# A change to a kernel

A Trainium2 kernel in raw Bass. Each change is traced through the code before it is run; then its result is given, and at the end why.

## The inputs

From the reference program:

~~~python
kernel_name = 'mk_rec_standalone_d1_rec_r8_22a765'
~~~

The reference program's inputs, by name, type and shape:

~~~text
r_numeric_feats: float32 [1024, 13]
r_user_input: int32 [1024]
r_item_input: int32 [1024]
r_categorical_feats: int32 [1024, 26]
L0_rec_user_emb: float32 [12500, 64]
L0_rec_item_emb: float32 [12500, 64]
L0_rec_cat_tables: float32 [26, 1250, 64]
L0_rec_num_W: float32 [13, 64]
L0_rec_num_b: float32 [13, 64]
L0_rec_Wc: float32 [4, 2624, 2624]
L0_rec_bc: float32 [4, 2624]
L0_rec_W0: float32 [2624, 1024]
L0_rec_b0: float32 [1024]
L0_rec_Wh: float32 [3, 1024, 1024]
L0_rec_bh: float32 [3, 1024]
L0_rec_Wf: float32 [3648, 1]
L0_rec_bf: float32 [1]
~~~

## The kernel

This version passes the check below. Parts that the changes do not touch are left out, as marked.

~~~python
import concourse.bass as bass
from concourse import mybir
from contextlib import ExitStack
P = 128
BATCH, HALVES = 1024, 2
HB = BATCH // HALVES
EMB, N_NUM, N_CAT, VOCAB, N_ROWS = 64, 13, 26, 1250, 12500
D = (2 + N_NUM + N_CAT) * EMB
MLP = 1024
NT = 21
GW = 3 * P
TAIL = 20
CAT_TILES = list(range(12)) + [18]
# ... lines 14 to 19 stand in the diff
NF = N_CAT + 2
NUMW = N_NUM * EMB
# ... lines 22 to 76 stand in the diff
    f32, f32r, i32 = mybir.dt.float32, mybir.dt.float32r, mybir.dt.int32
    ALU, ACT, AX = mybir.AluOpType, mybir.ActivationFunctionType, mybir.AxisListType
    with ExitStack() as ctx:
        def sb(name, shape, dt=f32):
            return ctx.enter_context(nc.sbuf_tensor(name, shape, dt))
        def sem(name):
            return ctx.enter_context(nc.semaphore(name))
        X = sb("X", [P, 3, NT, HB])
        F = sb("F", [P, HALVES, HB])
        x_hi, x_lo = sb("x_hi", [P, 3, HB], f32r), sb("x_lo", [P, 3, HB], f32r)
# ... lines 87 to 96 stand in the diff
        fold_T = sb("fold_T", [32, 7, P])
# ... lines 98 to 104 stand in the diff
        u_at = NT * HB - 6 * NUMW
        u_c = late[:, u_at:u_at + 2 * NUMW].rearrange("p (t c) -> p t c", t=2)
        u_raw = late[:, u_at + 2 * NUMW:u_at + 4 * NUMW].rearrange("p (t c) -> p t c", t=2)
        u_prod = late[:, u_at + 4 * NUMW:u_at + 6 * NUMW].rearrange("p (t c) -> p t c", t=2)
        early = X[:, 1, :, :].rearrange("p t b -> p (t b)")
# ... lines 110 to 112 left out
        ps = ctx.enter_context(nc.psum_tensor("ps", [P, 8, HB], f32))
        s_const = sem("s_const")
        s_idx = sem("s_idx")
        s_idx_ok = sem("s_idx_ok")
        s_rows = [sem(f"s_rows{i}") for i in range(2)]
        s_a_mm = sem("s_a_mm")
# ... lines 119 to 126 stand in the diff
        s_hi = sem("s_hi")
# ... lines 128 to 133 stand in the diff
        s_dve = sem("s_dve")
# ... lines 135 to 152 stand in the diff
            return group_width(ph, g) if static(g) else GW
        def out_tiles(ph, g):
            return ph.widths[g] // P if static(g) else 3
# ... lines 156 to 201 stand in the diff
        def _(sp):
            sp.dma_start(idx[:], idx_in).then_inc(s_idx, 16)
            sp.dma_start(idx_c, idx_cst).then_inc(s_idx, 16)
            sp.dma_start(F[:], feats).then_inc(s_const, 16)
            sp.dma_start(fold_w, fold).then_inc(s_const, 16)
            sp.dma_start(fold_T[:], fold_t).then_inc(s_const, 16)
            sp.dma_start(col[:], cols).then_inc(s_const, 16)
# ... lines 209 to 225 stand in the diff
                        src = stream[bass.ds(at + q * (3 * P * w), P * n * w)]
# ... lines 227 to 258 stand in the diff
                                table, j = (user, item)[f], N_CAT + f
                            else:
# ... lines 261 to 321 stand in the diff
                            if t == "F":
                                src = F[:, ph.half, :]
# ... lines 324 to 338 stand in the diff
        def _(dve):
            chain = [0]
            def link(ins):
                chain[0] += 1
# ... lines 343 to 345 left out
            nc.vector.sem_inc(s_out_tile, OUT0)
# ... lines 347 to 349 left out
            link(nc.vector.tensor_tensor(idx_f[:, 2], idx_f[:, 0], idx_f[:, 1], ALU.add))
            link(nc.vector.scalar_tensor_tensor(idx_f[:, 0], idx_f[:, 2], 0.0, idx_c[:, 1], ALU.max, ALU.min))
            nc.vector.tensor_tensor(idx_ok[:], idx_f[:, 0], idx_c[:, 2], ALU.add).then_inc(s_idx_ok, 1)
            dve.wait_ge(s_const, 16 * N_CONST)
            num, wf, bc = (sml[:, k * EMB:(k + 1) * EMB] for k in range(3))
# ... lines 355 to 377 stand in the diff
                    nc.vector.tensor_scalar(tile(ph.dst[0], ph.dst[1] + t), z, bias(ph, t), 0.0, ALU.add, ALU.max
                                            ).then_inc(s_part, 1)
                elif ph.kind == "logit" and g == 4 and m == 2:
                    nc.vector.scalar_tensor_tensor(tmp[0:UW, m % 2], z[0:UW, :], beta[:, 0:1], F[0:UW, ph.half, :],
                                                   ALU.add, ALU.mult).then_inc(s_part, 1)
                else:
                    k = in_order(ph, t) if ph.kind == "logit" else t
                    nc.vector.scalar_tensor_tensor(tmp[:, m % 2], z, bias(ph, k), tile(ph.x0, k),
# ... lines 386 to 394 stand in the diff
                    return
                dve.wait_ge(s_out_tile, t + (ph.tile0 + OUT0))
                if ph.kind == "relu_logit":
                    nc.vector.scalar_tensor_tensor(acc[:], tile(ph.dst[0], ph.dst[1] + t), wf_h(t), acc[:],
                                                   ALU.mult, ALU.add).then_inc(s_out_tile, 1)
                elif g == 4 and m == 2:
                    nc.vector.tensor_tensor(acc[0:UW, :], tmp[0:UW, m % 2], acc[0:UW, :], ALU.add
                                            ).then_inc(s_out_tile, 1)
                else:
                    nc.vector.scalar_tensor_tensor(acc[:], tmp[:, m % 2], wf_x(in_order(ph, t)), acc[:],
                                                   ALU.mult, ALU.add).then_inc(s_out_tile, 1)
            def wf_h(t):
                return col[:, 4 * NT + 32 + t:4 * NT + 33 + t]
            def wf_x(t):
                return col[:, 4 * NT + 40 + t:4 * NT + 41 + t]
# ... lines 410 to 420 stand in the diff
                        link(nc.vector.memset(acc[:], 0.0))
                    def step(q, b, first):
                        s3 = 3 * ph.steps * g + 3 * q + 3 * ph.step0
# ... lines 424 to 435 stand in the diff
                                src = F[rows, ph.half, :]
# ... lines 437 to 462 stand in the diff
                    pe.wait_ge(s_a, c - 1)
                for i in range(7):
# ... lines 465 to 502 stand in the diff
                        tiles = ph.c_tiles if b == "C" else [0, 1, 2]
# ... lines 504 to 520 stand in the diff
    import numpy as np
    import concourse.bacc as bacc
    from concourse.bass_utils import run_bass_kernel_spmd as run
    v = {k.replace("L0_rec_", "").replace("r_", "", 1) if k.startswith("r_") else k.replace("L0_rec_", ""):
# ... lines 525 to 532 left out
    rows = feature_rows()
    allr = np.concatenate(rows)
    Wc, W0, Wh = v["Wc"], v["W0"], v["Wh"]
# ... lines 536 to 538 left out
    def put(ph, tiles):
        at = 0
        for g in range(len(ph.widths)):
            w = group_width(ph, g)
            cut = [t[:, at:at + w] for t in tiles]
            at += w
# ... lines 545 to 551 stand in the diff
            put(ph, reorder(W0, rows[:12] + rows[18:20], np.arange(MLP)))
        elif ph.name[0] == "H":
            put(ph, [Wh[int(ph.name[1])][P * k:P * (k + 1)] for k in range(8)])
        elif ph.name == "L3":
# ... lines 556 to 558 left out
    stream = np.concatenate(parts)
    assert stream.size == STREAM, (stream.size, STREAM)
    num = np.zeros((7 * P, A_COLS), f4)
    n0 = 2 * EMB
# ... lines 563 to 570 stand in the diff
    base = np.array([VOCAB * j for j in range(N_CAT)] + [0, 0], f4)
    idx_cst = np.ascontiguousarray(np.broadcast_to(np.stack([np.tile(x, 8) for x in (size, size - 1, base)]),
                                                   (P, 3, 8 * NF)))
    fold = np.zeros((P, 7, P), f4)
# ... lines 575 to 583 left out
    feats = np.zeros((P, BATCH), f4)
    for c in (0, 64):
        feats[c:c + N_NUM] = v["numeric_feats"].T
        feats[c + N_NUM:c + N_FOLD] = 1.0
# ... lines 588 to 594 stand in the diff
    cols[:, 4 * NT:4 * NT + 8] = v["b0"].reshape(8, P).T
    for i in range(3):
        cols[:, 4 * NT + 8 * (i + 1):4 * NT + 8 * (i + 2)] = v["bh"][i].reshape(8, P).T
    cols[:, 4 * NT + 32:4 * NT + 40] = wf[D:].reshape(8, P).T
# ... lines 599 to 601 left out
    small = np.zeros((P, 3 * EMB + 1 + P + NT * UW), f4)
# ... lines 603 to 623 left out
~~~

## The check

Each version is built for the chip and then run in the instruction-level simulator with its race detector on. The run must end, and the outputs must be finite and agree with the reference within bounds. A version can fail by a data race, a semaphore race, a deadlock, NaN or inf, wrong values, a read of memory that it has not written, or a refusal by the build. The simulator fills memory that was never written with NaN and refuses most reads of bytes that still belong to an earlier tile.

## Change 1, to the kernel above

~~~diff
--- before.py
+++ after.py
@@ -14,6 +14,7 @@
 UI_TILE = 19
 NUM_TILES = [12, 13, 14, 15, 16, 17, TAIL]
 GATHERED = CAT_TILES + [UI_TILE]
+GS = 3
 A_COLS = 7 * GW + MLP
 A_CHUNKS = 16
 A_CW = A_COLS // A_CHUNKS
@@ -22,55 +23,58 @@
 UW = 32
 N_FOLD = 2 * N_NUM + 1
 class Phase:
-    def __init__(self, name, n_ab, c_tiles, widths, looped, kind):
-        self.name, self.n_ab, self.c_tiles, self.widths = name, n_ab, c_tiles, widths
-        self.looped, self.kind = looped, kind
-        self.steps = 2 * n_ab + 1
+    def __init__(self, name, k0, n_ab, c_tiles, widths, looped, kind, paired):
+        self.name, self.k0, self.n_ab, self.c_tiles, self.widths = name, k0, n_ab, c_tiles, widths
+        self.looped, self.kind, self.paired = looped, kind, paired
+        self.steps = 2 * n_ab + (1 if c_tiles else 0)
         self.folded = "F" in c_tiles
-        self.stacked = len(c_tiles) == 3
+        self.dma = {"A": 1, "B": 1, "C": 2 if self.folded else 1}
 def make_plan():
-    full = [GW] * 7
-    mlp = [GW, GW, 2 * P]
+    full, mlp, last = [GW] * 7, [GW, GW, 2 * P], [GW] * 5
+    folded, plain, hidden = [18, 19, "F"], [18, 19, TAIL], [6, 7]
     plan, step, group, tile, part = [], 0, 0, 0, 0
     fills = {"A": 0, "B": 0, "C": 0}
+    stream = 0
     for half in range(HALVES):
         x0, other = (0, 2) if half == 0 else (2, 0)
+        first = ([("L0a", 0, 1, [], full, False, "partial", 0, x0, 1),
+                  ("L0b", 6, 1, folded, full, True, "rest", 0, x0, 1)] if half == 0 else
+                 [("L0", 0, 2, folded, full, True, "first", EMB, x0, 1)])
         off = 0
-        for name, n_ab, c, widths, looped, kind, src, dst in (
-                ("L0", 2, [18, 19, "F"], full, True, "cross", x0, 1),
-                ("M0", 2, [18, 19, "F"], mlp, False, "relu", x0, (other, 0)),
-                ("H0", 1, [6, 7], mlp, False, "relu", (other, 0), (other, 8)),
-                ("H1", 1, [6, 7], mlp, False, "relu", (other, 8), (other, 0)),
-                ("H2", 1, [6, 7], mlp, False, "relu_logit", (other, 0), (other, 8)),
-                ("L1", 3, [18, 19, 20], full, True, "cross", 1, other),
-                ("L2", 3, [18, 19, 20], full, True, "cross", other, 1),
-                ("L3", 3, [18, 19, 20], [GW] * 5, False, "logit", 1, None)):
-            ph = Phase(name, n_ab, c, widths, looped, kind)
+        for *args, src, dst in first + [
+                ("M0", 0, 2, folded, mlp, False, "relu", 0, x0, (other, 0)),
+                ("H0", 0, 1, hidden, mlp, False, "relu", 0, (other, 0), (other, 8)),
+                ("H1", 0, 1, hidden, mlp, False, "relu", 0, (other, 8), (other, 0)),
+                ("H2", 0, 1, hidden, mlp, False, "relu_logit", 0, (other, 0), (other, 8)),
+                ("L1", 0, 3, plain, full, True, "cross", EMB, 1, other),
+                ("L2", 0, 3, plain, full, True, "cross", EMB, other, 1),
+                ("L3", 0, 3, plain, last, False, "logit", UW, 1, None)]:
+            ph = Phase(*args)
             ph.half, ph.x0 = half, x0
             ph.src = src if isinstance(src, tuple) else (src, 0)
             ph.dst = dst if isinstance(dst, tuple) else (dst, 0)
-            ph.step0, ph.group0, ph.tile0, ph.off = step, group, tile, off
+            ph.index, ph.step0, ph.group0, ph.tile0, ph.part0 = len(plan), step, group, tile, part
             ph.fills0 = dict(fills)
-            ph.index = len(plan)
-            ph.part0 = part
-            part += 0 if kind == "relu" else sum(widths) // P
-            ph.dma = {"A": 1, "B": 1, "C": 2 if ph.folded else 1}
+            if ph.name == "L0b":
+                ph.off, ph.sizes = 6 * P * GW, plan[-1].sizes
+            else:
+                ph.off = off
+                tiles = 14 if ph.name == "L0a" else 6 * ph.n_ab + (2 if ph.folded else len(ph.c_tiles))
+                ph.sizes = [P * tiles * group_width(ph, g) for g in range(len(ph.widths))]
+                off += sum(ph.sizes)
             plan.append(ph)
-            step += ph.steps * len(widths)
-            group += len(widths)
-            tile += sum(widths) // P
-            for b, n in (("A", n_ab), ("B", n_ab), ("C", 1)):
-                fills[b] += n * ph.dma[b] * len(widths)
-            if kind == "logit":
-                for b, n in (("A", n_ab), ("B", n_ab), ("C", 1)):
-                    fills[b] += n
-            for g in range(len(widths)):
-                off += group_size(ph, g)
-    return plan, off
+            n = len(ph.widths)
+            step += ph.steps * n
+            group += n
+            if ph.kind != "partial":
+                tile += sum(ph.widths) // P
+                part += 0 if ph.kind in ("relu", "first") else sum(ph.widths) // P
+            for b, k in (("A", ph.n_ab), ("B", ph.n_ab), ("C", 1 if ph.c_tiles else 0)):
+                fills[b] += k * (ph.dma[b] * n + (1 if ph.kind == "logit" else 0))
+        stream = off
+    return plan, stream
 def group_width(ph, g):
     return 2 * P if (ph.kind == "logit" and g == 4) else ph.widths[g]
-def group_size(ph, g):
-    return P * (6 * ph.n_ab + (2 if ph.folded else len(ph.c_tiles))) * group_width(ph, g)
 PLAN, STREAM = make_plan()
 def build(nc, stream, num_rows, u_rows, cat, user, item, idx_in, idx_cst, fold, fold_t, feats, u_cst,
           cols, small, out):
@@ -87,10 +91,11 @@
         w_hi, w_lo = sb("w_hi", [P, 3, GW], f32r), sb("w_lo", [P, 3, GW], f32r)
         raw = {b: sb("raw" + b, [P, 3, GW]) for b in "ABC"}
         A = sb("A", [P, A_COLS])
-        U = sb("U", [P, NT, UW])
-        G = sb("G", [P, 2, 4, P])
+        U = sb("U", [P, NT, 2 * UW])
+        G = sb("G", [P, GS, 4, P])
         acc = sb("acc", [P, HB])
         tmp = sb("tmp", [P, 2, HB])
+        swap = sb("swap", [P, HB])
         idx, idx_ok = sb("idx", [P, 8 * NF], i32), sb("idx_ok", [P, 8 * NF], i32)
         col = sb("col", [P, 8 * NT])
         sml = sb("sml", [UW, 3 * EMB])
@@ -98,7 +103,7 @@
         ident = sb("ident", [P, P])
         ones = col[:, 8 * NT - 1:8 * NT]
         beta = sb("beta", [UW, 1])
-        res = sb("res", [1, BATCH])
+        res = tmp[0:1, :, :].rearrange("p a b -> p (a b)")
         bf = sb("bf", [1, 1])
         late = X[:, 2, :, :].rearrange("p t b -> p (t b)")
         rows_buf = [late[:, i * 7 * A_CW:(i + 1) * 7 * A_CW].rearrange("p (t c) -> p t c", t=7) for i in range(2)]
@@ -119,8 +124,9 @@
         s_a = sem("s_a")
         s_uc = sem("s_uc")
         s_ur = [sem(f"s_ur{i}") for i in range(2)]
+        s_b1 = sem("s_b1")
         s_u = sem("s_u")
-        s_gather = [sem(f"s_gather{i}") for i in range(2)]
+        s_gather = [sem(f"s_gather{i}") for i in range(GS)]
         s_tp = sem("s_tp")
         s_x0 = sem("s_x0")
         s_raw = {b: sem("s_raw" + b) for b in "ABC"}
@@ -128,6 +134,9 @@
         s_lo = sem("s_lo")
         s_pe = sem("s_pe")
         s_out_tile = sem("s_out_tile")
+        s_early = sem("s_early")
+        s_swap = sem("s_swap")
+        s_sum = sem("s_sum")
         s_logit = sem("s_logit")
         s_res = sem("s_res")
         s_part = sem("s_part")
@@ -135,18 +144,18 @@
         s_stored = sem("s_stored")
         block = ctx.enter_context(nc.Block())
         N_CONST = 8
-        U_OPS = 7
-        U_DONE = 2 + U_OPS * NT
+        U_EARLY = 12
+        U_DONE = 2 + 2 * NT + 1
+        EARLY = 6
         LO0, PE0, OUT0 = 6, 3, 1
         def groups(eng, ph, body):
             body(0, ph.group0 % 2)
             if ph.looped:
-                with eng.Fori(0, 3) as r:
+                with eng.Fori(0, 2) as r:
                     body(2 * r + 1, (ph.group0 + 1) % 2)
                     body(2 * r + 2, ph.group0 % 2)
-            else:
-                for g in range(1, len(ph.widths)):
-                    body(g, (ph.group0 + g) % 2)
+            for g in range(5 if ph.looped else 1, len(ph.widths)):
+                body(g, (ph.group0 + g) % 2)
         def static(g):
             return isinstance(g, int)
         def width(ph, g):
@@ -156,46 +165,61 @@
         def raw_count(ph, g, q, b):
             per = ph.dma[b]
             n = ph.n_ab if b != "C" else 1
-            nth = pair["i"] if b != "C" else 0
+            nth = turn["i"] if b != "C" else 0
             if ph.kind == "logit" and static(g) and g == 4:
                 return 16 * (ph.fills0[b] + 4 * n * per + 2 * (nth + 1))
             return 16 * per * n * g + 16 * per * nth + 16 * (ph.fills0[b] + per)
-        pair = {}
+        turn = {}
         def ab_loop(eng, ph, body, straight=False):
-            pair["i"] = 0
+            turn["i"] = 0
             body(0, "A", True)
             body(1, "B", False)
             if ph.n_ab > 2 and not straight:
                 with eng.Fori(1, ph.n_ab) as i:
-                    pair["i"] = i
+                    turn["i"] = i
                     body(2 * i, "A", False)
                     body(2 * i + 1, "B", False)
             else:
                 for i in range(1, ph.n_ab):
-                    pair["i"] = i
+                    turn["i"] = i
                     body(2 * i, "A", False)
                     body(2 * i + 1, "B", False)
         prep_at = {}
-        order = NUM_TILES + GATHERED
-        prep_at[(0, "L0", 0, 0)] = NUM_TILES + GATHERED[0:3]
-        for q in range(1, 5):
-            prep_at[(0, "L0", 0, q)] = GATHERED[3 * q:3 * q + 3]
-        later = list(GATHERED + NUM_TILES)
-        for g in range(1, 5):
-            for q in range(7):
-                if later:
-                    prep_at[(0, "L3", g, q)] = [later.pop(0)]
-        prep_list = []
+        a_preps = {2: 0, 5: 1, 8: 2, 11: 3, 14: 4, 15: 5}
+        for (g, q), i in {(1, 0): 6, (2, 0): 7, (2, 1): 8, (3, 0): 9, (4, 0): 10, (4, 1): 11, (5, 1): 12,
+                          (6, 0): 13}.items():
+            prep_at[(0, "L0a", g, q)] = [GATHERED[i]]
+        for i, t in enumerate(GATHERED):
+            prep_at[(0, "L3", 1 + 2 * i // 7, 2 * i % 7)] = [t]
+        for i, t in enumerate(NUM_TILES):
+            prep_at[(0, "L3", 1 + (4 * i + 1) // 7, (4 * i + 1) % 7)] = [t]
+        prep_at = dict(sorted(prep_at.items(), key=lambda kv: (kv[0][1] == "L3", kv[0])))
+        prep_list = [(0, t) for t in NUM_TILES + GATHERED[0:EARLY]]
         for key, tiles in prep_at.items():
             for t in tiles:
-                prep_list.append((0 if key[1] == "L0" else 1, t))
+                prep_list.append((0 if key[1] == "L0a" else 1, t))
         prep_no = {ht: n for n, ht in enumerate(prep_list)}
         gather_list = [ht for ht in prep_list if ht[1] in GATHERED]
         gather_no = {ht: n for n, ht in enumerate(gather_list)}
-        def preps(ph, g, q):
+        def preps(ph, g, q, at):
             if not (static(g) and static(q)):
                 return []
-            return [(0 if ph.name == "L0" else 1, t) for t in prep_at.get((ph.half, ph.name, g, q), [])]
+            return [(0 if ph.name == "L0a" else 1, t) for t in at.get((ph.half, ph.name, g, q), [])]
+        copy_at = {(h, n, g + (q + 1) // (2 if n == "L0a" else 7), (q + 1) % (2 if n == "L0a" else 7)): tiles
+                   for (h, n, g, q), tiles in prep_at.items()}
+        def prep_in(ph, g):
+            return static(g) and any(k[0:3] == (ph.half, ph.name, g) for k in [*prep_at, *copy_at])
+        def pair_width(ph, g):
+            return ph.paired if static(g) and g == len(ph.widths) - 1 else 0
+        def before_last(ph, g):
+            for _ in range(2):
+                g -= 1
+                if g < 0:
+                    if ph.index == 0:
+                        return None
+                    ph = PLAN[ph.index - 1]
+                    g = len(ph.widths) - 1
+            return ph, g
         def prepared(ph, tiles):
             return max(prep_no[(ph.half, t)] for t in tiles) + 1
         @block.sync
@@ -209,17 +233,28 @@
             sp.dma_start(sml[:], small[0:UW, 0:3 * EMB]).then_inc(s_const, 16)
             sp.dma_start(bf[:], small[0:1, 3 * EMB:3 * EMB + 1]).then_inc(s_const, 16)
             sp.dma_start(ident[:], small[:, 3 * EMB + 1:3 * EMB + 1 + P]).then_inc(s_const, 16)
-            sp.dma_start(U[:], small[:, 3 * EMB + 1 + P:3 * EMB + 1 + P + NT * UW].rearrange("p (t c) -> p t c", t=NT)).then_inc(s_const, 16)
+            sp.dma_start(U[:, :, 0:UW], small[:, 3 * EMB + 1 + P:3 * EMB + 1 + P + NT * UW].rearrange("p (t c) -> p t c", t=NT)).then_inc(s_const, 16)
+            sp.dma_start(u_c, u_cst[:, 0:2]).then_inc(s_uc, 16)
+            sp.dma_start(u_prod[:, 0], u_cst[:, 2]).then_inc(s_uc, 16)
+            def load_u(t):
+                if t >= 2:
+                    sp.wait_ge(s_u, 2 * (t - 2) + 3)
+                sp.dma_start(u_raw[:, t % 2], u_rows[t]).then_inc(s_ur[t % 2], 16)
             for c in range(A_CHUNKS):
                 if c >= 2:
                     sp.wait_ge(s_a_mm, c - 1)
                 sp.dma_start(rows_buf[c % 2], num_rows[c]).then_inc(s_rows[c % 2], 16)
+                if c < U_EARLY:
+                    load_u(c)
             for ph in PLAN:
                 def sp_group(g, parity, ph=ph):
                     w = width(ph, g)
-                    at = ph.off + (sum(group_size(ph, k) for k in range(g)) if static(g) else 0)
-                    if not static(g):
-                        at = group_size(ph, 0) * g + at
+                    at = ph.off + sum(ph.sizes[:g]) if static(g) else ph.sizes[0] * g + ph.off
+                    if ph.name == "L0a" and g >= 1:
+                        load_u(U_EARLY - 1 + g)
+                    if ph.name == "L0b" and static(g) and g == 0:
+                        for t in range(U_EARLY + 6, NT):
+                            load_u(t)
                     def fill(q, b, first):
                         sp.wait_ge(s_lo, 3 * ph.steps * g + 3 * q + (3 * ph.step0 + 3))
                         n = 2 if b == "C" and ph.folded else (len(ph.c_tiles) if b == "C" else 3)
@@ -227,32 +262,31 @@
                         sp.dma_start(raw[b][:, 0:n, 0:w], src.rearrange("(p t c) -> p t c", p=P, t=n)
                                      ).then_inc(s_raw[b], 16)
                         if b == "C" and ph.folded:
-                            if ph.index == 0 and static(g) and g == 0:
+                            if ph.name == "L0b" and static(g) and g == 0:
                                 sp.wait_ge(s_a, A_CHUNKS)
-                            a0 = 0 if ph.name == "L0" else 7 * GW
+                            a0 = 7 * GW if ph.name == "M0" else 0
                             sp.dma_start(raw[b][:, 2, 0:w], A[:, bass.ds(GW * g + a0, w)]).then_inc(s_raw[b], 16)
                         if ph.kind == "logit" and g == 4:
                             if ph.half == 0 and static(q) and q == 0:
                                 sp.wait_ge(s_u, U_DONE)
-                            sp.dma_start(raw[b][:, :, w:w + UW], U[:, bass.ds(3 * q, 3), :]).then_inc(s_raw[b], 16)
+                            sp.dma_start(raw[b][:, :, w:w + 2 * UW], U[:, bass.ds(3 * q, 3), :]).then_inc(s_raw[b], 16)
                     ab_loop(sp, ph, fill, straight=ph.kind == "logit")
-                    fill(2 * ph.n_ab, "C", False)
+                    if ph.c_tiles:
+                        fill(2 * ph.n_ab, "C", False)
                 groups(sp, ph, sp_group)
             sp.wait_ge(s_res, HALVES)
-            sp.dma_start(out, res[:]).then_inc(s_stored, 16)
+            sp.dma_start(out, res).then_inc(s_stored, 16)
             sp.wait_ge(s_stored, 16)
         @block.gpsimd
         def _(pool):
-            nc.gpsimd.dma_start(u_c, u_cst[:, 0:2]).then_inc(s_uc, 16)
-            nc.gpsimd.dma_start(u_prod[:, 0], u_cst[:, 2]).then_inc(s_uc, 16)
             pool.wait_ge(s_idx_ok, 1)
             def gather(half):
                 for h, t in gather_list:
                     if h != half:
                         continue
                     n = gather_no[(h, t)]
-                    if n >= 2:
-                        pool.wait_ge(s_tp, prep_no[gather_list[n - 2]] + 1)
+                    if n >= GS:
+                        pool.wait_ge(s_tp, prep_no[gather_list[n - GS]] + 1)
                     for c in range(4):
                         for f in range(2):
                             if t == UI_TILE:
@@ -261,61 +295,72 @@
                                 table, j = cat, 2 * CAT_TILES.index(t) + f
                             at = (4 * h + c) * NF + j
                             nc.gpsimd.indirect_dma_start(
-                                out=G[:, n % 2, c, f * EMB:(f + 1) * EMB], out_offset=None, in_=table,
+                                out=G[:, n % GS, c, f * EMB:(f + 1) * EMB], out_offset=None, in_=table,
                                 in_offset=bass.IndirectOffsetOnAxis(ap=idx_ok[:, at:at + 1], axis=0)
-                            ).then_inc(s_gather[n % 2], 16)
+                            ).then_inc(s_gather[n % GS], 16)
             gather(0)
-            nc.gpsimd.dma_start(u_raw[:, 0], u_rows[0]).then_inc(s_ur[0], 16)
-            pool.wait_ge(s_uc, 32)
-            nc.gpsimd.tensor_tensor(u_c[:, 0], u_c[:, 0], u_prod[:, 0], ALU.mult).then_inc(s_u, 1)
-            nc.gpsimd.tensor_tensor(u_c[:, 1], u_c[:, 1], u_prod[:, 0], ALU.mult).then_inc(s_u, 1)
-            pool.wait_ge(s_u, 2)
-            pool.wait_ge(s_const, 16 * N_CONST)
-            for t in range(NT):
-                pool.wait_ge(s_u, U_OPS * t + 2)
-                if t + 1 < NT:
-                    nc.gpsimd.dma_start(u_raw[:, (t + 1) % 2], u_rows[t + 1]).then_inc(s_ur[(t + 1) % 2], 16)
-                pool.wait_ge(s_ur[t % 2], 16 * (t // 2 + 1))
-                rows = u_raw[:, t % 2].unsqueeze(1).to_broadcast([P, 2, NUMW])
-                nc.gpsimd.tensor_tensor(u_prod, rows, u_c, ALU.mult).then_inc(s_u, 1)
-                half, n = NUMW // 2, 1
-                while half >= N_NUM:
-                    pool.wait_ge(s_u, U_OPS * t + 2 + n)
-                    dst = U[:, t, 0:2 * N_NUM].rearrange("p (a c) -> p a c", a=2) if half == N_NUM else u_prod[:, :, 0:half]
-                    nc.gpsimd.tensor_tensor(dst, u_prod[:, :, 0:half], u_prod[:, :, half:2 * half], ALU.add
-                                            ).then_inc(s_u, 1)
-                    half, n = half // 2, n + 1
             gather(1)
         @block.scalar
         def _(act):
             act.wait_ge(s_const, 16 * N_CONST)
-            nc.scalar.copy(res[0:1, 0:1], bf[:])
+            nc.scalar.copy(swap[0:1, 0:1], bf[:])
             def prep(h, t, ph):
                 n = prep_no[(h, t)]
                 act.wait_ge(s_tp, n + 1)
                 if n == NT:
                     act.wait_ge(s_out_tile, ph.tile0 + OUT0)
                 nc.scalar.copy(X[:, 0 if h == 0 else 2, t, :], ps[:, 6 + n % 2, :]).then_inc(s_x0, 1)
+            for t in NUM_TILES:
+                prep(0, t, PLAN[0])
+            for c in range(A_CHUNKS):
+                act.wait_ge(s_a_mm, c + 1)
+                nc.scalar.copy(A[:, c * A_CW:(c + 1) * A_CW], ps[:, c % 2, 0:A_CW]).then_inc(s_a, 1)
+                if c in a_preps:
+                    prep(0, GATHERED[a_preps[c]], PLAN[0])
+            act.wait_ge(s_b1, 1)
+            def take_early(g, parity):
+                for m in range(3):
+                    t = 3 * g + m
+                    nc.scalar.activation(X[:, 1, t, :], ps[:, 3 * parity + m, :], ACT.Identity,
+                                         bias=col[:, t:t + 1]).then_inc(s_early, 1)
+            swaps = [0]
+            def exchange(ph, parity):
+                z, pw = ps[:, 3 * parity + 2, :], ph.paired
+                act.wait_ge(s_out_tile, ph.tile0 + OUT0)
+                if pw == EMB:
+                    nc.scalar.copy(swap[pw:2 * pw, :], z[0:pw, :])
+                nc.scalar.copy(swap[0:pw, :], z[pw:2 * pw, :]).then_inc(s_swap, 1)
             for ph in PLAN:
                 buf, base = ph.src
-                prev = PLAN[ph.index - 1] if ph.index else None
-                def act_group(g, parity, ph=ph, buf=buf, base=base, prev=prev):
-                    w = width(ph, g)
+                def act_group(g, parity, ph=ph, buf=buf, base=base):
+                    w, pw = width(ph, g), pair_width(ph, g)
+                    if static(g) and g == 0:
+                        before = (PLAN[ph.index - 1], len(PLAN[ph.index - 1].widths) - 1) if ph.index else None
+                    else:
+                        before = (ph, g - 1)
                     def step(q, b, first):
-                        for h, t in preps(ph, g, q):
+                        for h, t in preps(ph, g, q, copy_at):
                             prep(h, t, ph)
                         s3 = 3 * ph.steps * g + 3 * q + 3 * ph.step0
                         tiles = ph.c_tiles if b == "C" else [0, 1, 2]
                         act.wait_ge(s_raw[b], raw_count(ph, g, q, b))
                         if static(g) and g == 0:
-                            if ph.name in ("L0", "M0"):
-                                ready = [t for t in ph.c_tiles[0:2]] if b == "C" else [3 * q, 3 * q + 1, 3 * q + 2]
+                            if ph.name in ("L0", "L0a", "L0b", "M0"):
+                                ready = ph.c_tiles[0:2] if b == "C" else [ph.k0 + 3 * q + i for i in range(3)]
                                 act.wait_ge(s_x0, prepared(ph, ready))
                             elif b == "C":
                                 act.wait_ge(s_out_tile, ph.tile0 + OUT0)
                             else:
                                 writer = PLAN[ph.index - (5 if ph.name == "L1" else 1)]
                                 act.wait_ge(s_out_tile, 3 * q + (3 + writer.tile0 + OUT0))
+                        if static(q) and q == 1 and before is not None:
+                            bph, bg = before
+                            if bph.kind == "partial" or pair_width(bph, bg):
+                                act.wait_ge(s_pe, 3 * ph.steps * g + (3 * ph.step0 + PE0))
+                                if bph.kind == "partial":
+                                    take_early(bg, 1 - parity)
+                                else:
+                                    exchange(bph, 1 - parity)
                         for j, t in enumerate(tiles):
                             end = j == len(tiles) - 1
                             act.wait_ge(s_pe, s3 + (j - 2 + PE0))
@@ -324,15 +369,23 @@
                             elif b == "C":
                                 src = X[:, buf, base + t, :]
                             else:
-                                src = X[:, buf, bass.ds(3 * q + (base + t), 1), :].rearrange("p a b -> p (a b)")
+                                src = X[:, buf, bass.ds(3 * q + (base + ph.k0 + t), 1), :].rearrange("p a b -> p (a b)")
                             nc.scalar.copy(x_hi[:, j, :], src).then_inc(s_hi, 1)
-                            ww = w + UW if ph.kind == "logit" and w == 2 * P else w
-                            nc.scalar.copy(w_hi[:, j, 0:ww], raw[b][:, j, 0:ww]).then_inc(s_hi, 1 if not end or j == 2 else 3)
-                    ab_loop(act, ph, step, straight=bool(static(g) and any(k[0] == ph.half and k[1] == ph.name and k[2] == g for k in prep_at)))
-                    step(2 * ph.n_ab, "C", False)
+                            if pw:
+                                ww, pair = 2 * P + pw, slice(2 * P + pw, 2 * P + 2 * pw)
+                                nc.scalar.copy(w_lo[:, j, pair], raw[b][:, j, pair])
+                            else:
+                                ww = w
+                            nc.scalar.copy(w_hi[:, j, 0:ww], raw[b][:, j, 0:ww]).then_inc(s_hi, 3 if end and j == 1 else 1)
+                    ab_loop(act, ph, step, straight=prep_in(ph, g))
+                    if ph.c_tiles:
+                        step(2 * ph.n_ab, "C", False)
                 groups(act, ph, act_group)
+            last = PLAN[-1]
+            act.wait_ge(s_pe, 3 * (last.step0 + last.steps * 5) + PE0)
+            exchange(last, (last.group0 + 4) % 2)
+            act.wait_ge(s_logit, HALVES)
             for h in range(HALVES):
-                act.wait_ge(s_logit, h + 1)
                 nc.scalar.activation(res[0:1, h * HB:(h + 1) * HB], ps[0:1, 7 - h, :], ACT.Sigmoid,
                                      bias=bf[0:1, 0:1]).then_inc(s_res, 1)
         @block.vector
@@ -355,23 +408,47 @@
             link(nc.vector.tensor_tensor(wf, wf, bc, ALU.mult))
             link(nc.vector.tensor_tensor(num, num, wf, ALU.mult))
             link(nc.vector.tensor_reduce(beta[:], num, AX.X, ALU.add))
-            for c in range(A_CHUNKS):
-                dve.wait_ge(s_a_mm, c + 1)
-                nc.vector.tensor_copy(A[:, c * A_CW:(c + 1) * A_CW], ps[:, c % 2, 0:A_CW]).then_inc(s_a, 1)
+            nc.vector.tensor_scalar(col[:, 0:NT], col[:, 0:NT], 1.0, None, ALU.add).then_inc(s_b1, 1)
+            dve.wait_ge(s_uc, 32)
+            nc.vector.tensor_tensor(u_c[:, 0], u_c[:, 0], u_prod[:, 0], ALU.mult).then_inc(s_u, 1)
+            nc.vector.tensor_tensor(u_c[:, 1], u_c[:, 1], u_prod[:, 0], ALU.mult).then_inc(s_u, 1)
+            def make_u(t):
+                dve.wait_ge(s_ur[t % 2], 16 * (t // 2 + 1))
+                dve.wait_ge(s_u, 2 * t + 2)
+                rows = u_raw[:, t % 2].unsqueeze(1).to_broadcast([P, 2, NUMW])
+                nc.vector.tensor_tensor(u_prod, rows, u_c, ALU.mult).then_inc(s_u, 1)
+                dve.wait_ge(s_u, 2 * t + 3)
+                nc.vector.tensor_reduce(U[:, t, 0:2 * N_NUM], u_prod.rearrange("p a (j e) -> p (a j) e", e=EMB),
+                                        AX.X, ALU.add).then_inc(s_u, 1)
+            for t in range(U_EARLY):
+                make_u(t)
             def bias(ph, t):
-                at = {"L0": 0, "L1": NT, "L2": 2 * NT, "L3": 3 * NT, "M0": 4 * NT, "H0": 4 * NT + 8,
+                at = {"L0": 0, "L0b": 0, "L1": NT, "L2": 2 * NT, "L3": 3 * NT, "M0": 4 * NT, "H0": 4 * NT + 8,
                       "H1": 4 * NT + 16, "H2": 4 * NT + 24}[ph.name]
                 return col[:, bass.ds(at + t, 1)]
             def tile(b, k):
                 return X[:, b, bass.ds(k, 1), :].rearrange("p a b -> p (a b)")
             def in_order(ph, k):
                 return k if ph.kind != "logit" or k < 12 else k + 6
+            def halves(ph, parity):
+                n = 2 * EMB if ph.paired == EMB else ph.paired
+                pairs[0] += 1
+                dve.wait_ge(s_swap, pairs[0])
+                nc.vector.tensor_tensor(swap[0:n, :], ps[0:n, 3 * parity + 2, :], swap[0:n, :], ALU.add
+                                        ).then_inc(s_sum, 1)
+            pairs = [0]
             def take(ph, g, m, parity):
                 z = ps[:, 3 * parity + m, :]
+                if m == 2 and pair_width(ph, g):
+                    z = swap[:]
+                    dve.wait_ge(s_sum, pairs[0])
                 t = 3 * g + m
-                if ph.kind == "relu":
-                    if ph.name == "H0" and ph.half == 0 and t == 0:
-                        dve.wait_ge(s_u, U_DONE)
+                if ph.kind == "first":
+                    nc.vector.scalar_tensor_tensor(tile(1, t), z, bias(ph, t), tile(ph.x0, t), ALU.add, ALU.mult
+                                                   ).then_inc(s_out_tile, 1)
+                elif ph.kind == "rest":
+                    nc.vector.tensor_tensor(tmp[:, m % 2], z, tile(1, t), ALU.add).then_inc(s_part, 1)
+                elif ph.kind == "relu":
                     nc.vector.tensor_scalar(tile(ph.dst[0], ph.dst[1] + t), z, bias(ph, t), 0.0, ALU.add, ALU.max
                                             ).then_inc(s_out_tile, 1)
                 elif ph.kind == "relu_logit":
@@ -386,9 +463,13 @@
                                                    ALU.add, ALU.mult).then_inc(s_part, 1)
             def finish(ph, g, m):
                 t = 3 * g + m
-                if ph.kind == "relu":
+                if ph.kind in ("relu", "first"):
                     return
                 dve.wait_ge(s_part, t + (ph.part0 + 1))
+                if ph.kind == "rest":
+                    nc.vector.tensor_tensor(tile(1, t), tmp[:, m % 2], tile(ph.x0, t), ALU.mult
+                                            ).then_inc(s_out_tile, 1)
+                    return
                 if ph.kind == "cross":
                     nc.vector.tensor_tensor(tile(ph.dst[0], t), tmp[:, m % 2], tile(ph.src[0], t), ALU.add
                                             ).then_inc(s_out_tile, 1)
@@ -410,11 +491,18 @@
             for ph in PLAN:
                 buf, base = ph.src
                 def dve_group(g, parity, ph=ph, buf=buf, base=base):
-                    w = width(ph, g)
+                    w, pw = width(ph, g), pair_width(ph, g)
                     if static(g) and g == 0:
                         before = (PLAN[ph.index - 1], len(PLAN[ph.index - 1].widths) - 1) if ph.index else None
                     else:
                         before = (ph, g - 1)
+                    if ph.name == "L0a" and g >= 1:
+                        make_u(U_EARLY - 1 + g)
+                    if ph.name == "L0b" and static(g) and g == 0:
+                        for t in range(U_EARLY + 6, NT):
+                            make_u(t)
+                        dve.wait_ge(s_u, U_DONE - 1)
+                        nc.vector.tensor_copy(U[:, :, UW:2 * UW], U[:, :, 0:UW]).then_inc(s_u, 1)
                     if ph.name == "M0" and static(g) and g == 0:
                         if ph.half:
                             dve.wait_ge(s_logit, ph.half)
@@ -424,12 +512,17 @@
                         tiles = ph.c_tiles if b == "C" else [0, 1, 2]
                         for j, t in enumerate(tiles):
                             dve.wait_ge(s_hi, 6 * ph.steps * g + 6 * q + (6 * ph.step0 + 2 * j + 2))
-                            take_now = static(q) and q == 1 and before is not None and j < out_tiles(*before)
+                            take_now = (static(q) and q == 1 and before is not None and before[0].kind != "partial"
+                                        and j < out_tiles(*before))
                             if take_now:
                                 bph, bg = before
                                 if j == 0:
                                     dve.wait_ge(s_pe, 3 * ph.steps * g + (3 * ph.step0 + PE0))
+                                if ph.name == "L0b" and static(bg) and bg == 0 and j == 0:
+                                    dve.wait_ge(s_early, NT)
                                 take(bph, bg, j, 1 - parity)
+                                if j == 1 and pair_width(bph, bg):
+                                    halves(bph, 1 - parity)
                             stack = j == 2 and b == "C"
                             rows = slice(64, P) if stack else slice(0, P)
                             if t == "F":
@@ -437,26 +530,48 @@
                             elif b == "C":
                                 src = X[rows, buf, base + t, :]
                             else:
-                                src = X[:, buf, bass.ds(3 * q + (base + t), 1), :].rearrange("p a b -> p (a b)")
+                                src = X[:, buf, bass.ds(3 * q + (base + ph.k0 + t), 1), :].rearrange("p a b -> p (a b)")
                             dst = x_hi if stack else x_lo
                             nc.vector.tensor_tensor(dst[rows, j, :], src, x_hi[rows, j, :], ALU.subtract)
-                            ww = w + UW if ph.kind == "logit" and w == 2 * P else w
+                            ww = 2 * P + pw if pw else w
+                            if pw:
+                                nc.vector.tensor_tensor(w_hi[:, j, ww:ww + pw], raw[b][:, j, ww:ww + pw],
+                                                        w_hi[:, j, 2 * P:ww], ALU.subtract)
                             nc.vector.tensor_tensor(w_lo[:, j, 0:ww], raw[b][:, j, 0:ww], w_hi[:, j, 0:ww],
                                                     ALU.subtract).then_inc(s_lo, 1 if not (j == 1 and len(tiles) == 2) else 2)
                             if take_now:
                                 finish(bph, bg, j)
                     ab_loop(dve, ph, step)
-                    step(2 * ph.n_ab, "C", False)
+                    if ph.c_tiles:
+                        step(2 * ph.n_ab, "C", False)
                 groups(dve, ph, dve_group)
             last = PLAN[-1]
             dve.wait_ge(s_pe, 3 * (last.step0 + last.steps * 5) + PE0)
             for m in range(3):
+                if m == 2:
+                    halves(last, (last.group0 + 4) % 2)
                 take(last, 4, m, (last.group0 + 4) % 2)
                 finish(last, 4, m)
         @block.tensor
         def _(pe):
             nc.tensor.sem_inc(s_pe, PE0)
+            def prep(h, t):
+                n = prep_no[(h, t)]
+                if n >= 2:
+                    pe.wait_ge(s_x0, n - 1)
+                bank = ps[:, 6 + n % 2, :]
+                if t in GATHERED:
+                    k = gather_no[(h, t)]
+                    pe.wait_ge(s_gather[k % GS], 128 * (k // GS + 1))
+                    for c in range(4):
+                        mm = nc.tensor.transpose(bank[:, c * P:(c + 1) * P], G[:, k % GS, c, :], ident[:])
+                else:
+                    i = NUM_TILES.index(t)
+                    mm = nc.tensor.matmul(bank, fold_T[:, i, :], F[0:32, h, :], start=True, stop=True)
+                mm.then_inc(s_tp, 1)
             pe.wait_ge(s_const, 16 * N_CONST)
+            for t in NUM_TILES:
+                prep(0, t)
             for c in range(A_CHUNKS):
                 pe.wait_ge(s_rows[c % 2], 16 * (c // 2 + 1))
                 if c >= 2:
@@ -465,38 +580,29 @@
                     mm = nc.tensor.matmul(ps[:, c % 2, 0:A_CW], fold_w[:, i, :], rows_buf[c % 2][:, i, :],
                                           start=(i == 0), stop=(i == 6))
                 mm.then_inc(s_a_mm, 1)
+                if c in a_preps:
+                    prep(0, GATHERED[a_preps[c]])
             pe.wait_ge(s_a, A_CHUNKS)
-            def prep(h, t):
-                n = prep_no[(h, t)]
-                if n >= 2:
-                    pe.wait_ge(s_x0, n - 1)
-                bank = ps[:, 6 + n % 2, :]
-                if t in GATHERED:
-                    k = gather_no[(h, t)]
-                    pe.wait_ge(s_gather[k % 2], 128 * (k // 2 + 1))
-                    for c in range(4):
-                        mm = nc.tensor.transpose(bank[:, c * P:(c + 1) * P], G[:, k % 2, c, :], ident[:])
-                else:
-                    i = NUM_TILES.index(t)
-                    mm = nc.tensor.matmul(bank, fold_T[:, i, :], F[0:32, h, :], start=True, stop=True)
-                mm.then_inc(s_tp, 1)
             def logit(half):
                 if half == 0:
                     pe.wait_ge(s_x0, len(prep_list))
-                done = PLAN[(half + 1) * len(PLAN) // HALVES - 1]
+                done = [ph for ph in PLAN if ph.half == half][-1]
                 pe.wait_ge(s_out_tile, done.tile0 + 15 + OUT0)
                 nc.tensor.matmul(ps[0:1, 7 - half, :], ones, acc[:], start=True, stop=True).then_inc(s_logit, 1)
             for ph in PLAN:
                 def pe_group(g, parity, ph=ph):
                     mt = out_tiles(ph, g)
-                    if not (ph.index == 0 and static(g) and g == 0):
-                        if static(g):
-                            before = (3 * (g - 1) if g else -(PLAN[ph.index - 1].widths[-1] // P))
-                            pe.wait_ge(s_out_tile, ph.tile0 + before + OUT0)
+                    pw = pair_width(ph, g)
+                    if not static(g):
+                        pe.wait_ge(s_out_tile, 3 * g + (ph.tile0 - 3 + OUT0))
+                    elif before_last(ph, g) is not None:
+                        bph, bg = before_last(ph, g)
+                        if bph.kind == "partial":
+                            pe.wait_ge(s_early, 3 * bg + 3)
                         else:
-                            pe.wait_ge(s_out_tile, 3 * g + (ph.tile0 - 3 + OUT0))
+                            pe.wait_ge(s_out_tile, bph.tile0 + 3 * bg + out_tiles(bph, bg) + OUT0)
                     def step(q, b, first):
-                        for h, t in preps(ph, g, q):
+                        for h, t in preps(ph, g, q, prep_at):
                             prep(h, t)
                         if ph.half == 1 and ph.name == "L0" and static(g) and g == 0 and static(q) and q == 3:
                             logit(0)
@@ -504,17 +610,26 @@
                         for j, t in enumerate(tiles):
                             pe.wait_ge(s_lo, 3 * ph.steps * g + 3 * q + (3 * ph.step0 + j + 1 + LO0))
                             stack = j == 2 and b == "C"
-                            end = b == "C" and j == len(tiles) - 1
+                            last_step = b == "C" or (not ph.c_tiles and q == 2 * ph.n_ab - 1)
+                            end = last_step and j == len(tiles) - 1
+                            if ph.name == "L0b" and static(g) and g == 0 and b == "C" and j == 0:
+                                pe.wait_ge(s_early, NT)
                             for m in range(mt):
                                 bank = ps[:, 3 * parity + m, :]
                                 cs = slice(m * P, (m + 1) * P)
-                                nc.tensor.matmul(bank, w_hi[:, j, cs], x_hi[:, j, :], start=(first and j == 0), stop=False)
-                                mm = nc.tensor.matmul(bank, w_lo[:, j, cs], x_hi[:, j, :], start=False, stop=(end and stack))
+                                paired = m == 2 and pw
+                                mm = nc.tensor.matmul(bank, w_hi[:, j, cs], x_hi[:, j, :], start=(first and j == 0),
+                                                      stop=bool(end and stack and paired))
+                                if not paired:
+                                    mm = nc.tensor.matmul(bank, w_lo[:, j, cs], x_hi[:, j, :], start=False,
+                                                          stop=(end and stack))
                                 if not stack:
-                                    mm = nc.tensor.matmul(bank, w_hi[:, j, cs], x_lo[:, j, :], start=False, stop=end)
+                                    mm = nc.tensor.matmul(bank, (w_lo if paired else w_hi)[:, j, cs], x_lo[:, j, :],
+                                                          start=False, stop=end)
                             mm.then_inc(s_pe, 2 if (end and j == 1) else 1)
-                    ab_loop(pe, ph, step, straight=bool(static(g) and any(k[0] == ph.half and k[1] == ph.name and k[2] == g for k in prep_at)))
-                    step(2 * ph.n_ab, "C", False)
+                    ab_loop(pe, ph, step, straight=prep_in(ph, g))
+                    if ph.c_tiles:
+                        step(2 * ph.n_ab, "C", False)
                 groups(pe, ph, pe_group)
             logit(1)
 def kernel(**inputs):
@@ -545,7 +660,7 @@
             n = len(cut)
             for q in range(0, n, 3):
                 parts.append(np.stack(cut[q:q + 3], axis=1).reshape(-1))
-    for ph in PLAN[:len(PLAN) // 2]:
+    for ph in [ph for ph in PLAN if ph.half == 1]:
         if ph.name == "L0":
             put(ph, reorder(Wc[0], rows[:12] + rows[18:20], allr))
         elif ph.name == "M0":
@@ -563,8 +678,7 @@
     num[:NUMW, :7 * GW] = Wc[0][n0:n0 + NUMW][:, allr]
     num[:NUMW, 7 * GW:] = W0[n0:n0 + NUMW]
     num_rows = np.ascontiguousarray(num.reshape(7, P, A_CHUNKS, A_CW).transpose(2, 1, 0, 3))
-    num_ej = n0 + np.arange(NUMW).reshape(N_NUM, EMB).T.reshape(-1)
-    u_rows = np.ascontiguousarray(Wc[3][allr][:, num_ej].reshape(NT, P, NUMW))
+    u_rows = np.ascontiguousarray(Wc[3][allr][:, n0:n0 + NUMW].reshape(NT, P, NUMW))
     idx = np.concatenate([v["categorical_feats"], v["user_input"][:, None], v["item_input"][:, None]], axis=1)
     idx = np.ascontiguousarray(idx.reshape(8, P, NF).transpose(1, 0, 2).reshape(P, 8 * NF))
     size = np.array([VOCAB] * N_CAT + [N_ROWS] * 2, f4)
@@ -588,7 +702,7 @@
     feats = feats.reshape(P, HALVES, HB)
     wf = v["Wf"][:, 0]
     u_cst = np.ascontiguousarray(np.broadcast_to(
-        np.stack([v["num_W"].T.reshape(-1), v["num_b"].T.reshape(-1), wf[num_ej]]), (P, 3, NUMW)))
+        np.stack([v["num_W"].reshape(-1), v["num_b"].reshape(-1), wf[n0:n0 + NUMW]]), (P, 3, NUMW)))
     cols = np.zeros((P, 8 * NT), f4)
     for i in range(4):
         cols[:, i * NT:(i + 1) * NT] = v["bc"][i][allr].reshape(NT, P).T
~~~

### Trace

1. The hunks, in order.
 - Plan: half 0's L0 becomes L0a (6 tiles, no C) and L0b (tiles 6 to 11, C); `ph.sizes`, `paired` and kinds "first"/"rest" appear.
 - Buffers: U doubles to 64 columns, G has 3 slots, `swap` is new, `res` aliases `tmp`.
 - Semaphores: s_b1, s_early, s_swap, s_sum, and a third s_gather.
 - Control: Fori shrinks to 2 trips with groups 5 and 6 static; prep placement moves, with ACT copies one step later.
 - SP: loads u rows. Pool: gathers only.
 - ACT: evacuates A, runs `take_early` and `exchange`, writes `w_lo[pair]`.
 - DVE: `make_u`, `halves`, paired lo weights.
 - PE: early preps, paired matmuls, `before_last` waits.
 - Host: half-1 stream order and j-major u rows.

2. Space, bytes per partition: X 129024, F 4096, x 12288, w 9216, raw 13824, A 14848, U 5376, G 6144, acc 2048, tmp 4096, swap 2048, idx pair 1792, col 672, sml 768, fold_T 3584, ident 512, beta and bf 8. The sum is 210344. The Trainium skill gives about 208 KiB usable, so about 2,500 remain. Lines 110 to 112 are left out; printed uses suggest views there.

3. Stream. L0a sizes are P*14*GW and L0b starts at `6 * P * GW` with the same sizes. L0b q=2 adds 6 tiles, reaching tile 12, where the C pair sits. Half 1's L0 has 6*2+2 = 14 tiles, so the host order matches both halves.

4. Can raw be refilled too early in L0a, which alternates only A and B? Fill waits `s_lo` >= 3s+3; with LO0=6 that means step s-2 is finished, exactly the last user of that buffer.

5. U pipeline. Two u_c operations give s_u=2. `make_u(t)` waits 2t+2, product gives 2t+3, reduce 2t+4. `load_u(t)` waits 2(t-2)+3, the product that last read that slot. t=0..11 run early, 12..17 in L0a groups 1..6, 18..20 in L0b; the last reduce gives 44, `U_DONE - 1`, and the copy gives 45. The reduce merges (a j) with strides 832 = 13*64, legal, and the host order is now j-major to match. SP's load 20 needs product 18, made after DVE ends L0a; all L0a fills are issued by then. H0's removed wait on s_u is covered because DVE, which now makes U and also writes H0, has itself waited `s_u` >= `U_DONE - 1` before the copy.

6. Preps. Seven NUM, six early and eight in L0a make 21, so n=21 opens half 1. PE prep n waits `s_x0` >= n-1. At L3, PE preps at consecutive global steps s, s+1, s+2 need the copy of s, made by ACT at s+1. The last PE prep is group 4 q=5, copied in q=6, the static C step. `logit(0)` waits for the whole list before bank 7. Gather n waits for the transpose of n-3, matching three slots; a tile adds 8*16=128.

7. Startup. PE chunk c needs `s_a`, ACT's copy needs `s_a_mm`, and interleaved preps follow the same order on both engines (after chunks 2, 5, 8, 11, 14, 15). Pool's first three gathers need only idx_ok, made early by DVE. No cycle appears. s_const still has eight DMAs.

8. take_early: ACT group g+1, q=1, waits for PE's end of group g, then writes X[:,1]. That region held early constants: ACT has seen all 16 `s_a_mm`, and s_b1 follows DVE's index work. PE group g+2 waits `s_early` >= 3*bg+3.

9. L0b take reads tile(1,t). The DVE line `if ph.name == "L0b" and static(bg) and bg == 0` looks dead: L0b group 1 runs in Fori, where bg is an expression, and at group 0 `before` is partial. Is the read then unordered? PE executes `pe.wait_ge(s_early, NT)` at C of group 0, before the matmuls whose `s_pe` DVE awaits at its first take. The order is therefore carried through PE. The same wait protects banks for L0b group 1, whose `s_out_tile` wait is only 1. ACT posts the 21st s_early at L0b q=1, before C, so PE does not hang.

10. Algebra. bc+1 makes "first" x0*(z+b+1). "rest" adds the early part with bias to z and multiplies by x0, the same value. DVE's later bias reads of col are ordered through ACT's s_b1 wait and s_hi.

11. Pairing. For EMB, w_hi's last tile is [hi|lo] and w_lo's is [lo|hi]. Matmuls give hi*xhi+lo*xlo below and lo*xhi+hi*xlo above; the halves sum to the product. At the stacked tile x_hi holds hi and lo rows, so one w_hi matmul suffices and carries `stop`. This needs the tail's 64 rows repeated. 41*64 columns filling 21 full tiles agrees with that, but `feature_rows` is left out, so it is not judged. For UW, raw 256:320 carries U twice. Columns 320:384 are stale but finite, and only rows 0:64 are consumed.

12. Paired hazards. ACT's `w_lo[pair]` write follows the s_pe wait for PE's prior use of slot j and precedes the s_hi increment. DVE's `w_hi` lo write follows s_hi and precedes the s_lo increment PE awaits. s_hi remains 6 a step: with two tiles, 1+1+1+3.

13. Exchange. ACT waits for the previous group's PE end and `s_out_tile` >= tile0+1, so every earlier phase's swap reader is finished. DVE reads banks m=0 and 1 meanwhile; it reads bank m=2 only after s_swap. `halves` has one PSUM input, legal, and `take` for m=2 waits s_sum. Pair groups are all static, so `pairs` counts once per exchange: L1, L2, L3, then L0, L1, L2, L3. Starts 0, 32 and 64 are quadrant aligned.

14. PE bank reuse. M0 group 0 waits on L0b group 5; M0 group 1 on L0b group 6, taken at M0 group 0 q=1; H0 group 1 on M0 group 2 with two tiles. L1's writer is PLAN[index-5]: 6-5=1 (L0b), 14-5=9 (L0). All satisfiable.

15. `res` in tmp: ACT writes only after s_logit = 2, and logit(1) waits for the final `s_out_tile`, after the last tmp read.

16. Weighed: nothing printed breaks. The riskiest new access is L0b's DVE read of ACT's partial tiles, whose own wait vanishes; PE's `pe.wait_ge(s_early, NT)` closes it. Space is tight but fits. The forecast is a pass.

Verdict before the run: it passes the check (chance of passing: 82 in 100).

### Result

The version passed the check.

## Why change 1 passed

A near version failed with a data race:

~~~text
RaceCondition: Single-core race (core 0)
WRITE(tmp) without proper synchronization with prior op WRITE(tmp) which is DVE instruction #2954, but this WRITE is only synchronized with DVE instructions through #2953.
Prior Instruction I-12648 : DVE TensorScalarPtr wait:S[s_pe]>=1263 out=[dt.float32@tmp_set:[[1024, 128], [1, 512]]] in=[dt.float32@ps_set:[[4096, 128], [1, 512]], dt.float32@col_set+81:[[168, 128], [1, 1]], dt.float32@X_set+30720:[[32256, 128], [1, 512]]] op0=AluOpType.add reverse0=False op1=AluOpType.mult reverse1=False apply_transpose=False is_tensor_scalar_addr=False is_scalar_tensor_tensor=True is_tensor_tensor_scan=False negate_second_output=False  update:S[s_part]++1
[cut]
~~~

From that version to this one (the hunks that bear on the fault; 6 others are left out):

~~~diff
--- before.py
+++ after.py
@@ -384,6 +385,6 @@
             act.wait_ge(s_pe, 3 * (last.step0 + last.steps * 5) + PE0)
             exchange(last, (last.group0 + 4) % 2)
+            act.wait_ge(s_logit, HALVES)
             for h in range(HALVES):
-                act.wait_ge(s_logit, h + 1)
                 nc.scalar.activation(res[0:1, h * HB:(h + 1) * HB], ps[0:1, 7 - h, :], ACT.Sigmoid,
                                      bias=bf[0:1, 0:1]).then_inc(s_res, 1)
~~~

The weakest place is the output row's new home: `res = tmp[0:1, :, :].rearrange("p a b -> p (a b)")`. DVE writes and reads `tmp` until its last tile, and ACT's Sigmoid now writes there too. The kernel before the change gave `res` its own buffer.

What keeps it right is `act.wait_ge(s_logit, HALVES)` before the output loop. The second increment comes from `logit(1)`, which first waits for `done.tile0 + 15 + OUT0`. `finish` posts that count only after reading `tmp`.

The near version waited inside the loop with `s_logit, h + 1`. For h = 0 the value 1 was already there: `logit(0)` runs at half 1, L0, q = 3.

The message fits. `s_pe` >= 1263 is 3*420+3, DVE's wait before its tail. `col_set+81` is 3*21+18, L3's bias for tile 18, and `X_set+30720` is buffer 2, tile 18. So the prior write is `take(last, 4, 0, ...)` into `tmp[:, 0]`. The later writer is cut; it is likely ACT's first Sigmoid, into `tmp[0:1, 0, :]`. ACT's own 1263 wait orders it only behind the DVE work that PE consumed, so #2953 but not #2954.

The rule, from the code and the message: a wait orders an access only behind what its increment follows.

The trace in hindsight. The forecast was right. Step 15 decided it: "ACT writes only after s_logit = 2", with logit(1) behind the final `s_out_tile`, which is the protection the near version lacked. Step 16 ranked a different access as riskiest, L0b's partial tiles; step 9's chain through PE does hold (7 groups of 3 give 21 `s_early`).

Recounted: 210344 bytes, U_DONE 45, 21 preps before half 1, writers 6-5 = 1 and 14-5 = 9.

Step 2's reading of lines 110 to 112 as views was a guess; the successful build settles that the space suffices. Step 8's early-constant region and step 11's repeated tail rows rested on left-out lines; the pass settles both for the simulator. Chip behaviour is not run.

To carry over. When a result buffer is folded into scratch that another engine still uses, check that the wait before each write, taken at its own threshold, follows the last scratch access; a count already reached by an earlier half does not order the write behind later scratch accesses.
